# A change to a kernel

A Trainium2 kernel in raw Bass. Each change is traced through the code before it is run; then its result is given, and at the end why.

## The inputs

The reference program's inputs, by name, type and shape:

~~~text
x: float32 [8, 512, 1024]
ctx_2048: float32 [8, 512, 1024]
g_xattn: float32 [1]
g_ffn: float32 [1]
L0_xattn_time_decay: float32 [1024]
L0_xattn_time_first: float32 [1024]
L0_ffn_conv_w: float32 [1024, 2]
L0_ffn_Wq: float32 [1024, 512]
L0_ffn_Wk: float32 [1024, 512]
L0_ffn_Wv: float32 [1024, 1024]
L0_ffn_Wg: float32 [1024, 1024]
L0_ffn_router_w: float32 [16, 64, 2]
L0_ffn_Wout: float32 [1024, 1024]
~~~

## The kernel

This version passes the check below. Parts that the changes do not touch are left out, as marked.

~~~python
from contextlib import ExitStack
import concourse.bass as bass
from concourse import mybir
F32 = mybir.dt.float32
F16 = mybir.dt.float16
BF16 = mybir.dt.bfloat16
ALU = mybir.AluOpType
ACT = mybir.ActivationFunctionType
AX_X = mybir.AxisListType.X
AMAX = bass.bass_isa.ReduceOp.max
P = 128
NB = 8
TT = P // NB
SEG = TT + 1
C = 1024
KC = C // P
HALF = C // 2
H = 16
DK = 32
DV = 64
HG = 4
NG = H // HG
EPS = 1e-5
SHIFT = 40.0
U_MAX = 87.0
TINY = 1e-30
LN_BOUND = float(C) ** 0.5
HEAD_BOUND = float(DV) ** 0.5
W_TOP = 2.0 ** 14
H_TOP = 2.0 ** 15
G_TOP = 2.0 ** 14
UNITS = ("q", "k", "v0", "v1", "g0", "g1", "o0", "o1")
UQ, UK, UV, UG, UO = 0, 1, 2, 4, 6
def flamingo_layer(nc, x, ctxt, g_xattn, g_ffn, decay_cols, first_cols, conv_cols, w_q, w_k, w_v, w_g,
                   router, w_out, identity, causal, cos_rows, sin_rows, count_rows, head_rows, out):
    T = x.shape[1]
    N = T // TT
    LOOPED = (N - 3) // 3 * 3
# ... lines 39 to 43 left out
    with ExitStack() as ctx:
        def sb(name, shape, dt=F32):
            return ctx.enter_context(nc.sbuf_tensor(name, shape, dt))
        def bank(name):
            return ctx.enter_context(nc.psum_tensor(name, [P, HALF], F32))
        def sem(name):
            return ctx.enter_context(nc.semaphore(name))
        w_hi = sb("w_hi", [P, len(UNITS), KC, HALF], F16)
        w_lo = sb("w_lo", [P, len(UNITS), KC, HALF], F16)
        x_ring = sb("x_ring", [P, 3, C])
        vx = sb("vx", [P, C])
        ek = sb("ek", [P, C])
# ... lines 56 to 77 left out
        causal_m = sb("causal_m", [P, P])
# ... lines 79 to 84 left out
        def col(n):
            at[0] += n
            return small[:, at[0] - n:at[0]]
        dk = col(KC)
        eu = col(KC)
        cw0, cw1 = col(KC), col(KC)
        mx = col(len(UNITS) + 1)
        sw = col(len(UNITS) + 1)
        inv = col(len(UNITS))
# ... lines 94 to 100 left out
        ve1, ve2 = col(1), col(1)
        rs1, rs2 = col(1), col(1)
        nm1, nm2 = col(1), col(1)
        nb1, nb2 = col(1), col(1)
        delta = col(H)
        sgn = col(H)
        pr = col(H)
        coef = col(H)
        ctmp = col(H)
        osum = col(H)
        ossq = col(H)
        ftmp = col(H)
        fac = col(H)
        gmx = col(1)
        grc = col(1)
        gsc = col(1)
        usc = col(2)
        carry_b = sb("carry_b", [P, KC * NB])
        carry_a = sb("carry_a", [P, KC * NB])
        ps_t = (bank("ps_t0"), bank("ps_t1"))
        ps_g = (bank("ps_g0"), bank("ps_g1"))
        ps_s = (bank("ps_s0"), bank("ps_s1"))
        ps_o = (bank("ps_o0"), bank("ps_o1"))
        s_const, s_w = sem("const_loaded"), [sem(f"weight_loaded{n}") for n in range(4)]
        s_x, s_vl, s_store = sem("x_loaded"), sem("v_loaded"), sem("out_stored")
        s_cwmax, s_wsum, s_wall, s_wsc, s_whi, s_wlo = (sem(n) for n in
            ("conv_bound", "wsum_done", "wbound_all", "wscale_done", "whi_done", "wlo_done"))
        s_router, s_base = sem("router_loaded"), sem("base_done")
        s_ca, s_cv, s_cp = sem("const_act"), sem("const_dve"), sem("const_pool")
        s_etp, s_evp, s_yp, s_xnp = sem("ek_transposed"), sem("ev_transposed"), sem("y_transposed"), sem("xn_transposed")
        s_qp, s_kp, s_vp, s_gp, s_up = sem("q_proj"), sem("k_proj"), sem("v_proj"), sem("g_proj"), sem("out_proj")
        s_qtp, s_ktp, s_gtp = sem("q_transposed"), sem("k_transposed"), sem("gated_transposed")
        s_cump, s_sp, s_op = sem("cum_matmul"), sem("scores_matmul"), sem("o_matmul")
        s_bn1, s_ag1, s_rs1, s_nb1, s_e, s_ev = (sem(n) for n in
            ("bn1", "aggr1", "rstd1", "nbias1", "ek_done", "ev_done"))
        s_sega, s_segb = sem("seg_den_copied"), sem("seg_num_copied")
        s_fda, s_fdb = sem("first_den"), sem("first_num")
        s_sca, s_scb, s_sva, s_svb = sem("scan_den"), sem("scan_num"), sem("save_den"), sem("save_num")
        s_den, s_num, s_rec, s_y, s_x2 = (sem(n) for n in
            ("den_done", "num_done", "recip_done", "y_done", "x2_done"))
        s_bn2, s_ag2, s_rs2, s_nb2, s_xn = (sem(n) for n in
            ("bn2", "aggr2", "rstd2", "nbias2", "xn_done"))
        s_z, s_z2, s_pre, s_h, s_hhi, s_hlo = (sem(n) for n in
# ... lines 144 to 147 left out
        s_vr, s_dl = sem("v_router"), sem("delta_done")
        s_sgn, s_sv, s_th, s_pr, s_cum, s_cf = (sem(n) for n in
            ("sign_done", "signed_v", "tanh_done", "prob_done", "cum_done", "coef_done"))
        s_sm = sem("dve_small")
        s_qb, s_p, s_ob, s_o = sem("q_block"), sem("probs_done"), sem("o_part"), sem("o_done")
        s_os, s_oc, s_sq, s_ss = sem("o_sum"), sem("o_centred"), sem("o_square"), sem("o_var")
        s_os2 = sem("o_mean")
# ... lines 155 to 161 left out
        flat = "p u k n -> p (u k n)"
        stage = (w_hi[:, UO:UO + 2, :, :].rearrange(flat).bitcast(F32),
                 w_lo[:, UO:UO + 2, :, :].rearrange(flat).bitcast(F32), work[:, 0, :], work[:, 1, :])
        def wait_lo(eng, u):
            eng.wait_ge(s_wlo, u + 1)
        def unit(w, u):
            return w[:, u, :, :].rearrange("p k n -> p (k n)")
        def seg4(lo, hi):
            return seg[:, :].rearrange("p (c b t) -> p c t b", c=KC, b=NB)[:, :, lo:hi, :]
        seg_rows = seg[:, :].rearrange("p (s t) -> p s t", t=SEG)
        def tok(ap):
            return ap.rearrange("p (c t b) -> p c t b", t=TT, b=NB)
        def per_chunk(cols, lo, hi, n):
            return cols[:, lo:hi].rearrange("p (c o) -> p c o", o=1).to_broadcast([P, hi - lo, n])
        def per_head(cols, lo, hi, n):
            return cols[:, lo:hi].rearrange("p (h o) -> p h o", o=1).to_broadcast([P, hi - lo, n])
        def by_head(ap, d):
            return ap.rearrange("p (h d) -> p h d", d=d)
        def after(eng, s, value):
            if not isinstance(value, int) or value > 0:
                eng.wait_ge(s, value)
        def pipeline(eng, step):
            step(0, 0, True, True, True, False)
            with eng.Fori(1, LOOPED + 1, 3) as i:
                for r in range(3):
                    step(i + r, (1 + r) % 3, True, True, True, True)
            for i in range(LOOPED + 1, N - 2):
                step(i, i % 3, True, True, True, True)
            step(N - 2, (N - 2) % 3, True, True, False, True)
            step(N - 1, (N - 1) % 3, True, False, False, True)
            step(N, N % 3, False, False, False, True)
# ... lines 193 to 207 left out
        def _(sp):
            def load_x(j, slot):
                sp.dma_start(x_ring[:, slot, :], x_t[bass.ds(j * TT, TT), :, :]).then_inc(s_x, 16)
            def load_v(j):
                sp.dma_start(vx[:, :], v_t[bass.ds(j * TT, TT), :, :]).then_inc(s_vl, 16)
            def load_unit(u):
                if u >= 4:
                    sp.wait_ge(s_whi, u - 3)
                    wait_lo(sp, u - 4)
                sp.dma_start(stage[u % 4].rearrange("p (k n) -> p k n", k=KC),
                             w_src[u].rearrange("(k p) n -> p k n", p=P)).then_inc(s_w[u % 4], 16)
            load_x(0, 0)
            load_v(0)
# ... lines 221 to 235 left out
            load_unit(5)
            sp.wait_ge(s_xnp, 2)
            load_v(1)
            load_unit(6)
            load_unit(7)
            sp.wait_ge(s_base, 1)
            def step(i, slot, main, nxt, nxt2, prev):
                if prev:
                    after(sp, s_fin, 2 * i)
                    sp.dma_start(out_t[bass.ds((i - 1) * TT, TT), :, :], x_ring[:, (slot + 2) % 3, :])\
                      .then_inc(s_store, 16)
                if nxt2:
                    after(sp, s_store, 16 * i)
                    load_x(i + 2, (slot + 2) % 3)
                    after(sp, s_xnp, 2 * (i + 2))
                    load_v(i + 2)
            pipeline(sp, step)
            sp.wait_ge(s_store, 16 * N)
        @block.tensor
        def _(pe):
            def transposes(dst, src, s):
                for n in range(4):
                    last = nc.tensor.transpose(dst[:, n * P:(n + 1) * P], src[:, n * P:(n + 1) * P], ident[:, :])
                last.then_inc(s, 1)
            def project(dst, a_hi, a_lo, u, s, part=None):
                for kc in range(KC) if part is None else range(part * KC // 2, (part + 1) * KC // 2):
                    hi, lo = (a[:, kc * P:(kc + 1) * P] for a in (a_hi, a_lo))
                    nc.tensor.matmul(dst[:, :], hi, w_hi[:, u, kc, :], start=(kc == 0), stop=False)
                    nc.tensor.matmul(dst[:, :], hi, w_lo[:, u, kc, :], start=False, stop=False)
                    last = nc.tensor.matmul(dst[:, :], lo, w_hi[:, u, kc, :], start=False, stop=(kc == KC - 1))
                if part != 0:
                    last.then_inc(s, 1)
            def unit_ready(i, u):
                if isinstance(i, int) and i == 0:
                    pe.wait_ge(s_whi, u + 1)
                    wait_lo(pe, u)
            def step(i, slot, main, nxt, nxt2, prev):
                n, p = i + 1, i - 1
                if main:
                    unit_ready(i, UQ)
                    after(pe, s_hlo, 2 * i + 1)
                    after(pe, s_sg, 2 * i - 1)
                    project(ps_g[0], h_hi, h_lo, UQ, s_qp, 0)
                if nxt:
                    for g in range(2):
                        after(pe, s_e, n + 1)
                        after(pe, s_z, 2 * n)
                        after(pe, s_z2, 2 * n)
                        transposes(ps_t[g], ek[:, g * HALF:(g + 1) * HALF], s_etp)
                if main:
                    after(pe, s_hlo, 2 * (i + 1))
                    project(ps_g[0], h_hi, h_lo, UQ, s_qp, 1)
                    unit_ready(i, UK)
                    after(pe, s_sg, 2 * i)
                    project(ps_g[1], h_hi, h_lo, UK, s_kp, 0)
                if nxt:
                    for g in range(2):
                        after(pe, s_ev, n + 1)
                        after(pe, s_fda, 2 * n + g + 1)
                        transposes(ps_t[g], vx[:, g * HALF:(g + 1) * HALF], s_evp)
                if main:
                    project(ps_g[1], h_hi, h_lo, UK, s_kp, 1)
                    unit_ready(i, UV)
                    after(pe, s_q, i + 1)
                    project(ps_g[0], h_hi, h_lo, UV, s_vp)
                    for g in range(2):
                        after(pe, (s_rq, s_rk)[g], i + 1)
                        if nxt:
                            after(pe, s_fdb, 2 * n + g + 1)
                        elif g == 0:
                            after(pe, s_z, 2 * (i + 1))
                            after(pe, s_z2, 2 * (i + 1))
                        transposes(ps_t[g], (rot_q, rot_k)[g], (s_qtp, s_ktp)[g])
                    unit_ready(i, UV + 1)
                    after(pe, s_k, i + 1)
                    project(ps_g[1], h_hi, h_lo, UV + 1, s_vp, 0)
                if prev:
                    for g in range(2):
                        after(pe, s_gt, p + 1)
                        if main:
                            after(pe, (s_qt, s_kt)[g], i + 1)
                        else:
                            after(pe, s_gtlo, 2 * p)
                        transposes(ps_t[g], o_sb[:, g * HALF:(g + 1) * HALF], s_gtp)
                if main:
                    project(ps_g[1], h_hi, h_lo, UV + 1, s_vp, 1)
                if prev:
                    for g in range(2):
                        if main:
                            after(pe, s_vc, 2 * i + g + 1)
                        else:
                            after(pe, s_sg, 2 * p + g + 1)
                        for part in range(2):
                            if g == 0:
                                after(pe, s_gtlo, 2 * p + part + 1)
                            project(ps_g[g], gt_hi, gt_lo, UO + g, s_up, part)
                            if nxt and (g, part) == (0, 1):
                                y_transposes(n, p, prev)
                elif nxt:
                    y_transposes(n, p, prev)
                if main:
                    after(pe, s_sgn, i + 1)
                    after(pe, s_p, 4 * i)
                    nc.tensor.matmul(ps_s[0][:, 0:H], causal_m[:, :], sgn, start=True, stop=True)\
                      .then_inc(s_cump, 1)
                if nxt:
                    for g in range(2):
                        after(pe, s_xn, n + 1)
                        after(pe, s_x2, 2 * n + g + 1)
                        transposes(ps_t[g], vx[:, g * HALF:(g + 1) * HALF], s_xnp)
                if main:
                    for g in range(2):
                        unit_ready(i, UG + g)
                        if prev:
                            after(pe, s_fin, 2 * p + g + 1)
                        else:
                            after(pe, s_vc, 2 * i + g + 1)
                        for part in range(2):
                            project(ps_g[g], h_hi, h_lo, UG + g, s_gp, part)
                            if (g, part) == (0, 0):
                                scores(i, 0)
                                scores(i, 1)
                            elif (g, part) != (1, 1):
                                values(i, g)
                                scores(i, g + 2)
                    values(i, 2)
                    values(i, 3)
            def y_transposes(n, p, prev):
                for g in range(2):
                    after(pe, s_y, 2 * n + g + 1)
                    after(pe, s_fdb, 2 * n + g + 1)
                    if prev:
                        after(pe, s_gtlo, 2 * p + g + 1)
                    elif not isinstance(n, int) or n >= 1:
                        after(pe, (s_qt, s_kt)[g], n)
                    transposes(ps_t[g], fb[:, g * HALF:(g + 1) * HALF], s_yp)
            def scores(i, g):
                after(pe, s_qb, 4 * i + g + 1)
                after(pe, s_kt, i + 1)
                after(pe, s_p, 4 * i + g - 1)
                if g == 0:
                    after(pe, s_cum, i + 1)
                nc.tensor.matmul(ps_s[g % 2][:, :], k_sb[:, g * P:(g + 1) * P], q_blk[g % 2],
                                 start=True, stop=True).then_inc(s_sp, 1)
            def values(i, g):
                after(pe, s_p, 4 * i + g + 1)
                after(pe, s_sv, i + 1)
                after(pe, s_o, 4 * i + g - 1)
                for h in range(HG):
                    last = nc.tensor.matmul(ps_o[g % 2][:, h * P:(h + 1) * P], probs[g % 2][:, h * P:(h + 1) * P],
                                            v2[:, g * HG + h, :, :].rearrange("p s d -> p (s d)"),
                                            start=True, stop=True)
                last.then_inc(s_op, 1)
            pe.wait_ge(s_const, 16 * 7)
            step(-1, 2, False, True, True, False)
            pipeline(pe, step)
        @block.scalar
        def _(act):
            A = nc.scalar.activation
            act.wait_ge(s_const, 16 * 7)
            A(dk, dk, ACT.Exp).then_inc(s_ca, 1)
            act.wait_ge(s_ca, 1)
            A(dk, dk, ACT.Exp, scale=-1.0).then_inc(s_ca, 1)
            act.wait_ge(s_cv, 9)
            A(eu, eu, ACT.Exp).then_inc(s_ca, 1)
            A(tg, tg, ACT.Tanh).then_inc(s_ca, 1)
            A(delta[:, 0:KC], cw0, ACT.Abs).then_inc(s_ca, 1)
            A(sgn[:, 0:KC], cw1, ACT.Abs).then_inc(s_ca, 1)
            def bound_unit(u):
                act.wait_ge(s_w[u % 4], 16 * (u // 4 + 1))
                if u >= UO:
                    wait_lo(act, UG)
                A(unit(w_hi, u).bitcast(BF16), stage[u % 4], ACT.Abs, accum_out=mx[:, u:u + 1]).then_inc(s_wsum, 1)
            def split_unit(u):
                act.wait_ge(s_wsc, u + 1)
                A(unit(w_hi, u), stage[u % 4], ACT.Copy, scale=sw[:, u:u + 1]).then_inc(s_whi, 1)
            def exp_k(j, slot):
                act.wait_ge(s_nb1, j + 1)
                after(act, s_etp, 2 * j)
                A(ek[:, :], x_ring[:, slot, :], ACT.Exp, scale=rs1, bias=nb1).then_inc(s_e, 1)
            def fill_segments(j, ps_sem, carry, saved, free, free_at, done):
                after(act, free, free_at)
                after(act, saved, j)
                A(seg_rows[:, :, 0], carry[:, :], ACT.Copy).then_inc(done, 1)
                for g in range(2):
                    act.wait_ge(ps_sem, 2 * j + g + 1)
                    A(seg4(1, SEG)[:, g * 4:(g + 1) * 4, :, :], tok(ps_t[g][:, :]), ACT.Copy).then_inc(done, 1)
            def step(i, slot, main, nxt, nxt2, prev):
                n, p = i + 1, i - 1
                if nxt:
                    fill_denominator(n)
                if prev:
                    after(act, s_oc, p + 1)
                    after(act, s_sp, 4 * (p + 1))
                    A(squares, o_sb, ACT.Square).then_inc(s_sq, 1)
                if main:
                    if isinstance(i, int) and i == 0:
                        wait_lo(act, UO)
                        wait_lo(act, UO + 1)
                    act.wait_ge(s_qp, i + 1)
                    after(act, s_qb, 4 * i)
                    A(q_sb, ps_g[0][:, :], ACT.Silu, scale=inv[:, UQ:UQ + 1]).then_inc(s_q, 1)
                    if nxt:
                        fill_numerator(n)
                    act.wait_ge(s_kp, i + 1)
                    after(act, s_sp, 4 * i)
                    A(k_sb, ps_g[1][:, :], ACT.Copy, scale=inv[:, UK:UK + 1]).then_inc(s_k, 1)
                elif nxt:
                    fill_numerator(n)
                if main:
                    copy_v(i, 0)
                    act.wait_ge(s_qtp, i + 1)
                    A(q_sb, ps_t[0][:, :], ACT.Copy).then_inc(s_qt, 1)
                    act.wait_ge(s_ktp, i + 1)
                    A(k_sb, ps_t[1][:, :], ACT.Copy).then_inc(s_kt, 1)
                if prev:
                    for g in range(2):
                        act.wait_ge(s_gtp, 2 * p + g + 1)
                        act.wait_ge(s_ss, p + 1)
                        A(gt_hi[:, g * HALF:(g + 1) * HALF], ps_t[g][:, :], ACT.Copy).then_inc(s_gthi, 1)
                if main:
                    copy_v(i, 1)
                    act.wait_ge(s_dl, 2 * (i + 1))
                    after(act, s_cf, i)
                    A(pr, delta, ACT.Abs).then_inc(s_th, 1)
                    act.wait_ge(s_th, 2 * i + 1)
                    A(pr, pr, ACT.Tanh, scale=0.5).then_inc(s_th, 1)
                if nxt:
                    normed_x(n, (slot + 1) % 3)
                if main:
                    silu_gate(i, 0)
                if nxt:
                    silu_h(n)
                    split_h(n, 0)
                if main:
                    silu_gate(i, 1)
                if nxt:
                    split_h(n, 1)
                if nxt2:
                    exp_k(i + 2, (slot + 2) % 3)
            def fill_denominator(n):
                fill_segments(n, s_etp, carry_b, s_sva, s_pre, n, s_sega)
            def normed_x(n, slot):
                act.wait_ge(s_nb2, n + 1)
                act.wait_ge(s_evp, 2 * n + 2)
                A(vx[:, :], x_ring[:, slot, :], ACT.Identity, scale=rs2, bias=nb2).then_inc(s_xn, 1)
            def silu_h(n):
                act.wait_ge(s_pre, n + 1)
                A(fa[:, :], fa[:, :], ACT.Silu).then_inc(s_h, 1)
            def split_h(n, g):
                act.wait_ge(s_h, n + 1)
                after(act, s_gp, 2 * n)
                A(h_hi[:, g * HALF:(g + 1) * HALF], fa[:, g * HALF:(g + 1) * HALF], ACT.Copy,
                  scale=sw[:, len(UNITS):len(UNITS) + 1]).then_inc(s_hhi, 1)
            def fill_numerator(n):
                act.wait_ge(s_sva, n + 1)
                fill_segments(n, s_evp, carry_a, s_svb, s_den, n + 1, s_segb)
            def silu_gate(i, g):
                act.wait_ge(s_gp, 2 * i + g + 1)
                after(act, s_og, i)
                after(act, s_gm, i)
                A(sg[:, g * HALF:(g + 1) * HALF], ps_g[g][:, :], ACT.Silu,
                  scale=inv[:, UG + g:UG + g + 1]).then_inc(s_sg, 1)
            def copy_v(i, g):
                act.wait_ge(s_vp, 2 * i + g + 1)
                after(act, s_op, 4 * i)
                A(v2[:, g * 8:(g + 1) * 8, 0, :], by_head(ps_g[g][:, :], DV), ACT.Copy,
                  scale=inv[:, UV + g:UV + g + 1]).then_inc(s_vc, 1)
            exp_k(0, 0)
            fill_denominator(0)
            bound_unit(0)
            fill_numerator(0)
            bound_unit(1)
            split_unit(0)
            bound_unit(2)
            split_unit(1)
            bound_unit(3)
            split_unit(2)
            normed_x(0, 0)
            bound_unit(4)
            split_unit(3)
            silu_h(0)
            split_h(0, 0)
            split_h(0, 1)
            split_unit(4)
            bound_unit(5)
            split_unit(5)
            exp_k(1, 1)
            bound_unit(6)
            split_unit(6)
            bound_unit(7)
            split_unit(7)
            pipeline(act, step)
        @block.vector
        def _(dve):
            V = nc.vector
            U = len(UNITS)
            def scale_of(u, top, count):
                dve.wait_ge(s_wall, count)
                V.tensor_scalar(mx[:, u:u + 1], mx[:, u:u + 1], TINY, None, ALU.max).then_inc(s_sm, 1)
                dve.wait_ge(s_sm, 3 * count - 2)
                V.reciprocal(sw[:, u:u + 1], mx[:, u:u + 1]).then_inc(s_sm, 1)
                dve.wait_ge(s_sm, 3 * count - 1)
                V.tensor_scalar(sw[:, u:u + 1], sw[:, u:u + 1], top, None, ALU.mult).then_inc(s_sm, 1)
                dve.wait_ge(s_sm, 3 * count)
            def set_scale(u):
                scale_of(u, W_TOP, u + 2)
                V.tensor_scalar(inv[:, u:u + 1], mx[:, u:u + 1], mx[:, U:U + 1],
                                LN_BOUND / (W_TOP * H_TOP), ALU.mult, ALU.mult).then_inc(s_wsc, 1)
            def lo_unit(u):
                dve.wait_ge(s_whi, u + 1)
                if u >= UO:
                    wait_lo(dve, UG + 1)
                V.scalar_tensor_tensor(unit(w_lo, u), stage[u % 4], sw[:, u:u + 1], unit(w_hi, u),
                                       ALU.mult, ALU.subtract).then_inc(s_wlo, 1)
            def norm_stats(j, src, st, mv, s_bn, s_ag):
                after(dve, s_ag, j)
                for g in range(2):
                    last = V.bn_stats(st[:, 6 * g:6 * g + 6], src[:, g * HALF:(g + 1) * HALF])
                last.then_inc(s_bn, 1)
                dve.wait_ge(s_cv, 8)
                dve.wait_ge(s_bn, j + 1)
                V.bn_aggr(mv, st).then_inc(s_ag, 1)
            def recurrence_terms(n, done, dst, first):
                for g in range(2):
                    dve.wait_ge(done, 3 * n + g + 2)
                    V.tensor_tensor(dst[:, g * HALF:(g + 1) * HALF].rearrange("p (c n) -> p c n", n=P),
                                    ps_t[g][:, :].rearrange("p (c n) -> p c n", n=P),
                                    per_chunk(eu, 4 * g, 4 * g + 4, P), ALU.mult).then_inc(first, 1)
            def scan(n, scanned, carry, saved):
                V.tensor_tensor_scan(seg[:, :], decay[:, :], seg[:, :], 0.0, ALU.mult, ALU.add).then_inc(scanned, 1)
                dve.wait_ge(scanned, n + 1)
                V.tensor_copy(carry[:, :], seg_rows[:, :, TT]).then_inc(saved, 1)
                if isinstance(n, int) and n == 0:
                    V.tensor_copy(seg_rows[:, :, 0], seg_rows[:, :, 1]).then_inc(s_y0, 1)
                    dve.wait_ge(s_y0, 1 if carry is carry_b else 2)
            def add_state(dst, done):
                V.tensor_tensor(tok(dst), tok(dst), seg4(0, TT), ALU.add).then_inc(done, 1)
            def step(i, slot, main, nxt, nxt2, prev):
                n, p = i + 1, i - 1
                o_h = by_head(o_sb, DV)
                if prev:
                    dve.wait_ge(s_o, 4 * (p + 1))
                    after(dve, s_oc, p)
                    V.tensor_reduce(osum, o_h, AX_X, ALU.add).then_inc(s_os, 1)
                    dve.wait_ge(s_os, p + 1)
                    V.tensor_scalar(osum, osum, 1.0 / DV, None, ALU.mult).then_inc(s_os2, 1)
# ... lines 583 to 586 left out
                if prev:
                    dve.wait_ge(s_sq, p + 1)
                    V.tensor_reduce(ossq, by_head(squares, DV), AX_X, ALU.add).then_inc(s_ss, 1)
                if nxt:
                    denominator_add(n)
# ... lines 592 to 614 left out
                if main:
                    for g in range(2):
                        dve.wait_ge(s_vr, 2 * i + g + 1)
                        V.tensor_reduce(delta[:, g * 8:(g + 1) * 8], by_head(tmp[:, g * HALF:(g + 1) * HALF], DV),
                                        AX_X, ALU.add).then_inc(s_dl, 1)
                    dve.wait_ge(s_dl, 2 * (i + 1))
                    after(dve, s_sv, i)
                    V.tensor_scalar(sgn, delta, 0.0, 2.0, ALU.is_ge, ALU.mult).then_inc(s_ob, 1)
                    dve.wait_ge(s_ob, 5 * i + 1)
                    V.tensor_scalar(sgn, sgn, -1.0, None, ALU.add).then_inc(s_sgn, 1)
                if nxt:
                    residual(n, (slot + 1) % 3)
# ... lines 627 to 629 left out
                if main:
                    dve.wait_ge(s_cump, i + 1)
                    after(dve, s_cf, i)
                    V.tensor_tensor(ctmp, ps_s[0][:, 0:H], sgn, ALU.mult).then_inc(s_cum, 1)
                    dve.wait_ge(s_cum, i + 1)
                    V.tensor_scalar(ctmp, ctmp, cnt_c[:, :], None, ALU.add).then_inc(s_pr, 1)
# ... lines 636 to 667 left out
                if main:
                    head_out(i, 2)
                    head_out(i, 3)
            def final(p, g, slot):
                part = slice(g * HALF, (g + 1) * HALF)
                dve.wait_ge(s_up, 2 * p + g + 1)
                V.scalar_tensor_tensor(x_ring[:, slot, part], ps_g[g][:, :], usc[:, g:g + 1], x_ring[:, slot, part],
                                       ALU.mult, ALU.add).then_inc(s_fin, 1)
            def denominator_scan(n):
                after(dve, s_hlo, 2 * n)
                recurrence_terms(n, s_sega, fa, s_fda)
                scan(n, s_sca, carry_b, s_sva)
            def denominator_add(n):
                dve.wait_ge(s_fda, 2 * n + 2)
                add_state(fa, s_den)
            def numerator(n):
                after(dve, s_yp, 2 * n)
                recurrence_terms(n, s_segb, fb, s_fdb)
                scan(n, s_scb, carry_a, s_svb)
                dve.wait_ge(s_fdb, 2 * n + 2)
                add_state(fb, s_num)
            def recurrence_output(n, g):
                part = slice(g * HALF, (g + 1) * HALF)
                dve.wait_ge(s_den, n + 1)
                V.reciprocal(fa[:, part], fa[:, part]).then_inc(s_rec, 1)
                dve.wait_ge(s_num, n + 1)
                dve.wait_ge(s_rec, 2 * n + g + 1)
                V.tensor_tensor(fb[:, part], fb[:, part], fa[:, part], ALU.mult).then_inc(s_y, 1)
            def residual(n, slot):
                xs = x_ring[:, slot, :]
                for g in range(2):
                    dve.wait_ge(s_yp, 2 * n + g + 1)
                    part = slice(g * HALF, (g + 1) * HALF)
                    V.scalar_tensor_tensor(xs[:, part], ps_t[g][:, :], tg[:, 0:1], xs[:, part],
                                           ALU.mult, ALU.add).then_inc(s_x2, 1)
                dve.wait_ge(s_x2, 2 * (n + 1))
                norm_stats(n, xs, st2, mv2, s_bn2, s_ag2)
            def conv_sum(n):
                dve.wait_ge(s_z, 2 * (n + 1))
                dve.wait_ge(s_z2, 2 * (n + 1))
                V.tensor_tensor(tok(fa[:, :])[:, :, :, 1:NB], tok(fa[:, :])[:, :, :, 1:NB],
                                tok(seg[:, 0:C])[:, :, :, 0:NB - 1], ALU.add).then_inc(s_pre, 1)
            def h_low(n):
                for g in range(2):
                    dve.wait_ge(s_hhi, 2 * n + g + 1)
                    part = slice(g * HALF, (g + 1) * HALF)
                    V.scalar_tensor_tensor(h_lo[:, part], fa[:, part], sw[:, U:U + 1], h_hi[:, part],
                                           ALU.mult, ALU.subtract).then_inc(s_hlo, 1)
            def conv_products(n, g):
                dve.wait_ge(s_y, 2 * n + 2)
                dve.wait_ge(s_xnp, 2 * n + g + 1)
                V.tensor_tensor(fa[:, g * HALF:(g + 1) * HALF].rearrange("p (c n) -> p c n", n=P),
                                ps_t[g][:, :].rearrange("p (c n) -> p c n", n=P),
                                per_chunk(cw1, 4 * g, 4 * g + 4, P), ALU.mult).then_inc(s_z, 1)
                V.tensor_tensor(seg[:, g * HALF:(g + 1) * HALF].rearrange("p (c n) -> p c n", n=P),
                                ps_t[g][:, :].rearrange("p (c n) -> p c n", n=P),
                                per_chunk(cw0, 4 * g, 4 * g + 4, P), ALU.mult).then_inc(s_z2, 1)
            def mask(i, g):
                dve.wait_ge(s_sp, 4 * i + g + 1)
                after(dve, s_op, 4 * i + g - 1)
                if g < 2:
                    dve.wait_ge(s_ktp, i + 1)
                V.tensor_tensor(probs[g % 2].rearrange("p (h l) -> p h l", h=HG),
                                ps_s[g % 2][:, :].rearrange("p (h l) -> p h l", h=HG),
                                causal_m[:, :].rearrange("p (o l) -> p o l", o=1)
                                .to_broadcast([P, HG, P]), ALU.mult).then_inc(s_p, 1)
            def gate_scale(i):
                dve.wait_ge(s_sg, 2 * (i + 1))
                after(dve, s_us, i)
                V.tensor_reduce(gmx, sg, AX_X, ALU.max, apply_absolute_value=True).then_inc(s_gm, 1)
                dve.wait_ge(s_gm, i + 1)
                V.tensor_scalar(gmx, gmx, TINY, None, ALU.max).then_inc(s_gm2, 1)
                dve.wait_ge(s_gm2, i + 1)
                after(dve, s_gs, i)
# ... lines 742 to 745 left out
                V.tensor_scalar(gsc, grc, G_TOP / HEAD_BOUND, None, ALU.mult).then_inc(s_gs, 1)
            def first_norm(j, slot):
                dve.wait_ge(s_x, 16 * (j + 1))
                norm_stats(j, x_ring[:, slot, :], st1, mv1, s_bn1, s_ag1)
            def q_block(i, g):
                dve.wait_ge(s_qt, i + 1)
                after(dve, s_sp, 4 * i + g - 1)
                if g < 2:
                    after(dve, s_up, 2 * i)
                V.tensor_tensor(q_blk[g % 2].rearrange("p (h l) -> p h l", h=HG),
                                q_sb[:, g * P:(g + 1) * P].rearrange("p (o l) -> p o l", o=1)
                                .to_broadcast([P, HG, P]),
                                head_m[:, :].rearrange("p (h o) -> p h o", o=1).to_broadcast([P, HG, P]),
                                ALU.mult).then_inc(s_qb, 1)
            def head_out(i, g):
                dve.wait_ge(s_op, 4 * i + g + 1)
                after(dve, s_gtp, 2 * i)
                both = ps_o[g % 2][:, :].rearrange("p (h s d) -> p h s d", h=HG, s=2)
                part = by_head(tmp[:, g * HG * DV:(g + 1) * HG * DV], DV)
                V.tensor_tensor(part, both[:, :, 1, :], per_head(sgn, g * HG, (g + 1) * HG, DV), ALU.mult)\
                 .then_inc(s_ob, 1)
                dve.wait_ge(s_ob, 5 * i + g + 2)
                V.tensor_tensor(by_head(o_sb[:, g * HG * DV:(g + 1) * HG * DV], DV), both[:, :, 0, :], part,
                                ALU.add).then_inc(s_o, 1)
            for cols, value in ((nhalf, -0.5), (eps_c, EPS), (dv_c, 1.0 / DV), (shift1, -SHIFT), (shift2, 0.0)):
                V.memset(cols, value).then_inc(s_cv, 1)
            V.memset(carry_a[:, :], 0.0).then_inc(s_cv, 1)
            V.memset(carry_b[:, :], 0.0).then_inc(s_cv, 1)
            V.memset(decay[:, :], 0.0).then_inc(s_cv, 1)
            dve.wait_ge(s_const, 16 * 7)
            V.tensor_scalar(eu, eu, U_MAX, None, ALU.min).then_inc(s_cv, 1)
            first_norm(0, 0)
            dve.wait_ge(s_cv, 9)
            dve.wait_ge(s_ca, 6)
            V.tensor_copy(decay[:, :].rearrange("p (c b t) -> p c b t", c=KC, b=NB)[:, :, :, 1:SEG],
                          dk.rearrange("p (c o q) -> p c o q", o=1, q=1).to_broadcast([P, KC, NB, TT]))\
             .then_inc(s_cv, 1)
            V.tensor_tensor(delta[:, 0:KC], delta[:, 0:KC], sgn[:, 0:KC], ALU.add).then_inc(s_cv, 1)
            dve.wait_ge(s_cv, 11)
            V.tensor_reduce(mx[:, U:U + 1], delta[:, 0:KC], AX_X, ALU.max).then_inc(s_cwmax, 1)
            scale_of(U, H_TOP / LN_BOUND, 1)
            denominator_scan(0)
            denominator_add(0)
            numerator(0)
            set_scale(0)
            recurrence_output(0, 0)
            recurrence_output(0, 1)
            set_scale(1)
            lo_unit(0)
            residual(0, 0)
            set_scale(2)
            lo_unit(1)
            set_scale(3)
            conv_products(0, 0)
            conv_products(0, 1)
            conv_sum(0)
            first_norm(1, 1)
            set_scale(4)
            lo_unit(2)
            h_low(0)
            lo_unit(3)
            set_scale(5)
            lo_unit(4)
            dve.wait_ge(s_router, 16 * 7)
            V.tensor_tensor(router_d[:, :], router_d[:, :], x_ring[:, 2, :], ALU.subtract).then_inc(s_base, 1)
            lo_unit(5)
            set_scale(6)
            lo_unit(6)
            set_scale(7)
            for g in range(2):
                V.tensor_scalar(base[:, g:g + 1], mx[:, UO + g:UO + g + 1], tg[:, 1:2], 1.0 / W_TOP,
                                ALU.mult, ALU.mult).then_inc(s_base, 1)
            lo_unit(7)
            dve.wait_ge(s_base, 3)
            pipeline(dve, step)
        @block.gpsimd
        def _(pool):
            G = nc.gpsimd
            U = len(UNITS)
            def bound_all(u, s, count):
                pool.wait_ge(s, count)
                G.partition_all_reduce(mx[:, u:u + 1], mx[:, u:u + 1], P, AMAX).then_inc(s_wall, 1)
            def norm_scale(j, mv, ve, rs, nm, nb, shift, s_ag, s_rs, s_nb):
                pool.wait_ge(s_ag, j + 1)
                G.tensor_tensor(ve, mv[:, 1:2], eps_c[:, 0:1], ALU.add).then_inc(s_rs, 1)
                pool.wait_ge(s_rs, 3 * j + 1)
                G.tensor_tensor(rs, ve, nhalf[:, 0:1], ALU.pow).then_inc(s_rs, 1)
                pool.wait_ge(s_rs, 3 * j + 2)
                after(pool, s_nb, j)
                G.tensor_tensor(nm, mv[:, 0:1], rs, ALU.mult).then_inc(s_rs, 1)
                pool.wait_ge(s_rs, 3 * j + 3)
                G.tensor_tensor(nb, shift, nm, ALU.subtract).then_inc(s_nb, 1)
            def first_scale(j):
                norm_scale(j, mv1, ve1, rs1, nm1, nb1, shift1, s_ag1, s_rs1, s_nb1)
            def second_scale(j):
                norm_scale(j, mv2, ve2, rs2, nm2, nb2, shift2, s_ag2, s_rs2, s_nb2)
            def exp_kv(j):
                pool.wait_ge(s_e, j + 1)
                pool.wait_ge(s_vl, 16 * (j + 1))
                G.tensor_tensor(vx[:, :], vx[:, :], ek[:, :], ALU.mult).then_inc(s_ev, 1)
            def head_factors(p):
                pool.wait_ge(s_ss, p + 1)
                pool.wait_ge(s_cf, p + 1)
                G.tensor_tensor(ftmp, coef, coef, ALU.mult).then_inc(s_fp, 1)
                pool.wait_ge(s_fp, 6 * p + 1)
                G.tensor_tensor(ftmp, ftmp, ossq, ALU.mult).then_inc(s_fp, 1)
                pool.wait_ge(s_fp, 6 * p + 2)
                G.tensor_tensor(ftmp, ftmp, dv_c, ALU.mult).then_inc(s_fp, 1)
                pool.wait_ge(s_fp, 6 * p + 3)
                G.tensor_tensor(ftmp, ftmp, eps_c, ALU.add).then_inc(s_fp, 1)
                pool.wait_ge(s_fp, 6 * p + 4)
                G.tensor_tensor(fac, ftmp, nhalf, ALU.pow).then_inc(s_fp, 1)
                pool.wait_ge(s_fp, 6 * p + 5)
                G.tensor_tensor(fac, fac, coef, ALU.mult).then_inc(s_fp, 1)
                pool.wait_ge(s_fp, 6 * p + 6)
                pool.wait_ge(s_gs, p + 1)
                G.tensor_tensor(fac, fac, gsc.to_broadcast([P, H]), ALU.mult).then_inc(s_f, 1)
            def step(i, slot, main, nxt, nxt2, prev):
                n, p = i + 1, i - 1
                if prev:
                    pool.wait_ge(s_sq, p + 1)
                    pool.wait_ge(s_sg, 2 * (p + 1))
                    G.tensor_tensor(o_sb, o_sb, sg, ALU.mult).then_inc(s_og, 1)
                if prev:
                    head_factors(p)
                if main:
                    pool.wait_ge(s_k, i + 1)
                    after(pool, s_op, 4 * i)
# ... lines 874 to 877 left out
                    for g in range(2):
                        pool.wait_ge(s_vc, 2 * i + g + 1)
                        G.tensor_tensor(by_head(tmp[:, g * HALF:(g + 1) * HALF], DV), v2[:, g * 8:(g + 1) * 8, 0, :],
                                        by_head(router_d[:, g * HALF:(g + 1) * HALF], DV), ALU.mult)\
                         .then_inc(s_vr, 1)
                if nxt:
                    second_scale(n)
                if main:
                    pool.wait_ge(s_sgn, i + 1)
                    G.tensor_tensor(v2[:, :, 1, :], v2[:, :, 0, :], per_head(sgn, 0, H, DV), ALU.mult)\
                     .then_inc(s_sv, 1)
                if nxt2:
                    first_scale(i + 2)
                if nxt2:
                    exp_kv(i + 2)
            pool.wait_ge(s_cv, 8)
            first_scale(0)
            bound_all(U, s_cwmax, 1)
            exp_kv(0)
            for u in range(4):
                bound_all(u, s_wsum, u + 1)
            second_scale(0)
            bound_all(4, s_wsum, 5)
            first_scale(1)
            bound_all(5, s_wsum, 6)
            exp_kv(1)
            bound_all(6, s_wsum, 7)
            bound_all(7, s_wsum, 8)
            pool.wait_ge(s_router, 16 * 7)
            pool.wait_ge(s_base, 1)
            pipeline(pool, step)
_INPUTS = ("x", "ctx_2048", "g_xattn", "g_ffn", "decay", "first", "conv", "wq", "wk", "wv", "wg", "router", "wout",
           "identity", "causal", "cos", "sin", "count", "heads")
def _shape_constants():
    import numpy as np
    f = np.float32
    t, b = np.arange(P) // NB, np.arange(P) % NB
    inv_freq = (f(1.0) / f(10000.0) ** (np.arange(0, DK, 2, dtype=f) / f(DK))).astype(f)
    angle = b.astype(f)[:, None] * inv_freq[None, :]
    cos, sin = np.cos(angle).astype(f), np.sin(angle).astype(f)
    return {
        "identity": np.eye(P, dtype=f),
        "causal": ((t[:, None] == t[None, :]) & (b[:, None] <= b[None, :])).astype(f),
# ... lines 921 to 925 left out
def kernel(**inputs):
# ... lines 927 to 930 left out
    layout = {
        "x": a["x"], "ctx_2048": a["ctx_2048"],
        "g_xattn": a["g_xattn"].reshape(1, 1), "g_ffn": a["g_ffn"].reshape(1, 1),
        "decay": a["L0_xattn_time_decay"].reshape(KC, P).T, "first": a["L0_xattn_time_first"].reshape(KC, P).T,
        "conv": a["L0_ffn_conv_w"].reshape(KC, P, 2).transpose(2, 1, 0),
        "wq": a["L0_ffn_Wq"], "wk": a["L0_ffn_Wk"], "wv": a["L0_ffn_Wv"], "wg": a["L0_ffn_Wg"],
        "router": a["L0_ffn_router_w"].reshape(C, 2).T, "wout": a["L0_ffn_Wout"],
# ... lines 938 to 941 left out
    for name in _INPUTS:
        arr = np.ascontiguousarray(layout[name])
        arrays[f"in_{name}"] = arr
        args.append(nc.dram_tensor(f"in_{name}", arr.shape, mybir.dt.from_np(arr.dtype), kind="ExternalInput").ap())
    out = nc.dram_tensor("out", a["x"].shape, F32, kind="ExternalOutput").ap()
# ... lines 947 to 950 left out
~~~

## The check

Each version is built for the chip and then run in the instruction-level simulator with its race detector on. The run must end, and the outputs must be finite and agree with the reference within bounds. A version can fail by a data race, a semaphore race, a deadlock, NaN or inf, wrong values, a read of memory that it has not written, or a refusal by the build. The simulator fills memory that was never written with NaN and refuses most reads of bytes that still belong to an earlier tile. The race detector takes semaphore waits and drains, with what follows from them, as order. Queue order serves between TensorE's matmuls and transposes, except in the row-tile case below; on another engine it does not order a compute instruction's write after an earlier compute instruction's read, whatever the distance. It also counts as data races, when nothing orders them, two engines on one PSUM bank and 32-partition quadrant, reads included; two matmuls from different row tiles of one tiling mode into one bank and quadrant; and two Pool instructions in which different Q7 cores both read or both write the same 16 partitions, the cores being counted from each operand's start partition. A wait on an engine's compute instruction covers its earlier compute instructions. Most reads of SBUF or PSUM bytes last written under another tensor's name are refused, padding included.

## Change 1, to the kernel above

~~~diff
--- before.py
+++ after.py
@@ -123,8 +123,8 @@
         ps_o = (bank("ps_o0"), bank("ps_o1"))
         s_const, s_w = sem("const_loaded"), [sem(f"weight_loaded{n}") for n in range(4)]
         s_x, s_vl, s_store = sem("x_loaded"), sem("v_loaded"), sem("out_stored")
-        s_cwmax, s_wsum, s_wall, s_wsc, s_whi, s_wlo = (sem(n) for n in
-            ("conv_bound", "wsum_done", "wbound_all", "wscale_done", "whi_done", "wlo_done"))
+        s_max, s_wsum, s_wall, s_wsc, s_whi, s_wlo = (sem(n) for n in
+            ("max_done", "wsum_done", "wbound_all", "wscale_done", "whi_done", "wlo_done"))
         s_router, s_base = sem("router_loaded"), sem("base_done")
         s_ca, s_cv, s_cp = sem("const_act"), sem("const_dve"), sem("const_pool")
         s_etp, s_evp, s_yp, s_xnp = sem("ek_transposed"), sem("ev_transposed"), sem("y_transposed"), sem("xn_transposed")
@@ -278,7 +278,7 @@
                     project(ps_g[0], h_hi, h_lo, UQ, s_qp, 0)
                 if nxt:
                     for g in range(2):
-                        after(pe, s_e, n + 1)
+                        after(pe, s_e, 2 * n + g + 1)
                         after(pe, s_z, 2 * n)
                         after(pe, s_z2, 2 * n)
                         transposes(ps_t[g], ek[:, g * HALF:(g + 1) * HALF], s_etp)
@@ -333,16 +333,10 @@
                                 y_transposes(n, p, prev)
                 elif nxt:
                     y_transposes(n, p, prev)
-                if main:
-                    after(pe, s_sgn, i + 1)
-                    after(pe, s_p, 4 * i)
-                    nc.tensor.matmul(ps_s[0][:, 0:H], causal_m[:, :], sgn, start=True, stop=True)\
-                      .then_inc(s_cump, 1)
-                if nxt:
-                    for g in range(2):
-                        after(pe, s_xn, n + 1)
-                        after(pe, s_x2, 2 * n + g + 1)
-                        transposes(ps_t[g], vx[:, g * HALF:(g + 1) * HALF], s_xnp)
+                if main and prev:
+                    sign_sums(i)
+                if nxt and (prev or not main):
+                    xn_transposes(n)
                 if main:
                     for g in range(2):
                         unit_ready(i, UG + g)
@@ -353,13 +347,29 @@
                         for part in range(2):
                             project(ps_g[g], h_hi, h_lo, UG + g, s_gp, part)
                             if (g, part) == (0, 0):
-                                scores(i, 0)
-                                scores(i, 1)
+                                if prev:
+                                    scores(i, 0)
+                                    scores(i, 1)
+                                else:
+                                    sign_sums(i)
                             elif (g, part) != (1, 1):
+                                if (g, part) == (0, 1) and not prev:
+                                    scores(i, 0)
+                                    scores(i, 1)
+                                    xn_transposes(n)
                                 values(i, g)
                                 scores(i, g + 2)
                     values(i, 2)
                     values(i, 3)
+            def sign_sums(i):
+                after(pe, s_sgn, i + 1)
+                after(pe, s_p, 4 * i)
+                nc.tensor.matmul(ps_s[0][:, 0:H], causal_m[:, :], sgn, start=True, stop=True).then_inc(s_cump, 1)
+            def xn_transposes(n):
+                for g in range(2):
+                    after(pe, s_xn, 2 * n + g + 1)
+                    after(pe, s_x2, 2 * n + g + 1)
+                    transposes(ps_t[g], vx[:, g * HALF:(g + 1) * HALF], s_xnp)
             def y_transposes(n, p, prev):
                 for g in range(2):
                     after(pe, s_y, 2 * n + g + 1)
@@ -412,7 +422,9 @@
             def exp_k(j, slot):
                 act.wait_ge(s_nb1, j + 1)
                 after(act, s_etp, 2 * j)
-                A(ek[:, :], x_ring[:, slot, :], ACT.Exp, scale=rs1, bias=nb1).then_inc(s_e, 1)
+                for g in range(2):
+                    part = slice(g * HALF, (g + 1) * HALF)
+                    A(ek[:, part], x_ring[:, slot, part], ACT.Exp, scale=rs1, bias=nb1).then_inc(s_e, 1)
             def fill_segments(j, ps_sem, carry, saved, free, free_at, done):
                 after(act, free, free_at)
                 after(act, saved, j)
@@ -478,7 +490,9 @@
             def normed_x(n, slot):
                 act.wait_ge(s_nb2, n + 1)
                 act.wait_ge(s_evp, 2 * n + 2)
-                A(vx[:, :], x_ring[:, slot, :], ACT.Identity, scale=rs2, bias=nb2).then_inc(s_xn, 1)
+                for g in range(2):
+                    part = slice(g * HALF, (g + 1) * HALF)
+                    A(vx[:, part], x_ring[:, slot, part], ACT.Identity, scale=rs2, bias=nb2).then_inc(s_xn, 1)
             def silu_h(n):
                 act.wait_ge(s_pre, n + 1)
                 A(fa[:, :], fa[:, :], ACT.Silu).then_inc(s_h, 1)
@@ -523,7 +537,6 @@
             exp_k(1, 1)
             bound_unit(6)
             split_unit(6)
-            bound_unit(7)
             split_unit(7)
             pipeline(act, step)
         @block.vector
@@ -782,7 +795,7 @@
              .then_inc(s_cv, 1)
             V.tensor_tensor(delta[:, 0:KC], delta[:, 0:KC], sgn[:, 0:KC], ALU.add).then_inc(s_cv, 1)
             dve.wait_ge(s_cv, 11)
-            V.tensor_reduce(mx[:, U:U + 1], delta[:, 0:KC], AX_X, ALU.max).then_inc(s_cwmax, 1)
+            V.tensor_reduce(mx[:, U:U + 1], delta[:, 0:KC], AX_X, ALU.max).then_inc(s_max, 1)
             scale_of(U, H_TOP / LN_BOUND, 1)
             denominator_scan(0)
             denominator_add(0)
@@ -810,6 +823,9 @@
             V.tensor_tensor(router_d[:, :], router_d[:, :], x_ring[:, 2, :], ALU.subtract).then_inc(s_base, 1)
             lo_unit(5)
             set_scale(6)
+            dve.wait_ge(s_w[(U - 1) % 4], 32)
+            V.tensor_reduce(mx[:, U - 1:U], stage[(U - 1) % 4], AX_X, ALU.max,
+                            apply_absolute_value=True).then_inc(s_max, 1)
             lo_unit(6)
             set_scale(7)
             for g in range(2):
@@ -840,7 +856,7 @@
             def second_scale(j):
                 norm_scale(j, mv2, ve2, rs2, nm2, nb2, shift2, s_ag2, s_rs2, s_nb2)
             def exp_kv(j):
-                pool.wait_ge(s_e, j + 1)
+                pool.wait_ge(s_e, 2 * (j + 1))
                 pool.wait_ge(s_vl, 16 * (j + 1))
                 G.tensor_tensor(vx[:, :], vx[:, :], ek[:, :], ALU.mult).then_inc(s_ev, 1)
             def head_factors(p):
@@ -892,7 +908,7 @@
                     exp_kv(i + 2)
             pool.wait_ge(s_cv, 8)
             first_scale(0)
-            bound_all(U, s_cwmax, 1)
+            bound_all(U, s_max, 1)
             exp_kv(0)
             for u in range(4):
                 bound_all(u, s_wsum, u + 1)
@@ -902,7 +918,7 @@
             bound_all(5, s_wsum, 6)
             exp_kv(1)
             bound_all(6, s_wsum, 7)
-            bound_all(7, s_wsum, 8)
+            bound_all(U - 1, s_max, 2)
             pool.wait_ge(s_router, 16 * 7)
             pool.wait_ge(s_base, 1)
             pipeline(pool, step)
~~~

### Trace

1. The hunks in order.
- Names: `s_cwmax` becomes `s_max`.
- PE ek transposes wait `s_e` at `2 * n + g + 1`.
- PE step: `sign_sums` and `xn_transposes` stay in place when `prev` holds. In step 0 they move inside the UG loop, and scores 0 and 1 move from after (0,0) to after (0,1).
- New helpers `sign_sums` and `xn_transposes`, the latter waiting `s_xn` at `2 * n + g + 1`.
- ACT `exp_k` writes ek in two halves, two `s_e` increments.
- ACT `normed_x` writes vx in two halves, two `s_xn` increments.
- ACT prologue: `bound_unit(7)` removed.
- DVE: conv bound increments `s_max`; a new abs-max `tensor_reduce` of `stage[3]` into `mx[:, 7:8]` follows `set_scale(6)`.
- Pool: `exp_kv` waits `s_e` at `2 * (j + 1)`; `bound_all(U, s_max, 1)` and `bound_all(U - 1, s_max, 2)`.

2. Counts of `s_e`. `exp_k(0)` gives 1 and 2, `exp_k(1)` gives 3 and 4. PE at step -1 (n=0) waits 1 and 2; at step 0 (n=1) 3 and 4; in a middle trip n=5, 11 and 12; at n=N-1, 2N-1 and 2N. `exp_k` runs for j=0 to N-1, total 2N. Pool waits 2, 4, up to 2N. Each value has one producer, ACT. PE half g reads `ek[:, g*HALF:...]`, exactly the half that increment covers.

3. Can `exp_k(j)` overwrite ek while Pool still reads it in `exp_kv(j-1)`? `exp_k(i+2)` follows `normed_x(i+1)` on ACT, which waits `s_evp` at `2 * n + 2`. PE issued those transposes after `s_ev` at n+1, so Pool's read is finished. `exp_k(1, 1)` comes after `normed_x(0, 0)` likewise. PE's reads are covered by `after(act, s_etp, 2 * j)`.

4. Is rs1 or nb1 rewritten under the second Exp half? `first_scale(j)` on Pool comes after `exp_kv(j-1)`, which waited `s_e` at 2j, both halves. For rs2/nb2, `second_scale(n)` waits `s_ag2`, which follows `s_yp` of n. PE issues `y_transposes(n)` after `xn_transposes(n-1)`, whose g=1 waited `s_xn` at 2n. With the moved block: xn(0) runs in step -1 (`not main`), y(1) in step 0; xn(1) in step 0, y(2) in step 1. The chain survives.

5. Counts of `s_xn`: `normed_x(0)` gives 1, 2 and `normed_x(1)` 3, 4. PE waits 1, 2, then 3, 4, then 2n+1, 2n+2. ACT writing vx half 1 while PE reads half 0 touches disjoint columns. The next vx load on SP waits `s_xnp` at `2 * (i + 2)`, i.e. after both transposes.

6. x_ring: `residual(n)` writes the slot that `exp_k(n)` read. It waits `s_yp`, which depends on `s_y`, `s_den`, `s_sega`, `s_etp` at 2n+2 and so `s_e` at 2n+2. Both halves are read by then.

7. Step 0 on PE, now: UG part 0, `sign_sums(0)`, UG part 1 (`s_gp`=1), scores(0,0), scores(0,1), `xn_transposes(1)`, values(0,0), scores(0,2), UG+1 part 0, values(0,1), scores(0,3), UG+1 part 1 (`s_gp`=2), values 2 and 3. Each piece appears once. Steps with `prev` keep the old sequence; step -1 has `main` False and runs only xn.

8. Does step 0 deadlock? UG part 0 needs `s_whi` 5, `s_wlo` 5 and `s_vc` 1, all before anything dependent on sign sums. `sign_sums` needs `s_sgn` 1, produced by DVE before `residual(1)`. DVE then waits `s_cump` 1, supplied after one half projection. scores(0,0) needs `s_qb` 1, `s_kt` 1, `s_cum` 1; `s_p` thresholds are -1 and 0, so no mask is needed. `xn_transposes(1)` needs `s_xn` 3 and 4: ACT `normed_x(1)` waits `s_nb2` 2 (Pool, after residual) and `s_evp` 4, neither behind scores. ACT then waits `s_gp` 1, already issued ahead of scores, and `s_pre` 2, which needs `s_xnp` 4. `split_h(1, 0)` waits `s_gp` 2, reached after values(0,1), which needs masks 0 and 1.

9. Remaining question: does DVE place `q_block(i, 0)` and `q_block(i, 1)` ahead of `conv_products(n, 0)`? If it waited for `s_xnp` 3 first, PE would sit at `s_qb` 1. Those calls are in left-out lines of DVE's `step` (627 to 629 and 636 to 667), so this stays open. Masks ahead of or behind the products both work, since scores 0 and 1 precede xn and xn needs no mask. No printed line makes a cycle.

10. PSUM in the moved part. ps_t[g] before xn(1) holds y(1), and `s_x2` at 3 and 4 shows DVE has read it. ps_s[0] takes the sign sums, DVE reads it, `s_cum` 1 gates scores(0,0). ps_g[0] is free by `s_vc` 1. `h_hi` is overwritten only after `s_gp` 2, i.e. after the last gate projection.

11. Removed `bound_unit(7)` took away ACT's waits `s_w[3]` at 32 and `wait_lo(act, UG)`. `split_unit(7)` reads `stage[3]` after `s_wsc` 8; DVE gave that after its own `dve.wait_ge(s_w[(U - 1) % 4], 32)`, so arrival follows transitively. It writes w_hi unit 7, which overlays `stage[0]` (unit 4): `bound_unit(6)` still waits `s_wlo` 5 on ACT. The old bf16 scratch in w_hi unit 7 has no other reader.

12. New reduce: `stage[3]` is `work[:, 1, :]`, fp32, 4096 columns; output `mx[:, 7:8]` is [P,1]. It is an SBUF to SBUF DVE reduction with the same abs option that `gate_scale` uses. `s_w[3]` is 16 from unit 3 and 32 from unit 7. SP's `load_unit(7)` waits `s_whi` 4 and `s_wlo` 4, both supplied before the DVE wait. It also sits behind `s_xnp` 2 from step -1, unaffected.

13. Chain for unit 7: DVE `s_max` 2, Pool's ninth `s_wall`, `set_scale(7)` waits `s_wall` 9. Pool reaches it after `bound_all(6)`, fed by `s_wsum` 7 from ACT's `bound_unit(6)`; `set_scale(6)` waits `s_wall` 8, already past. ACT's `split_unit(6)` needs `s_wsc` 7 and lets `lo_unit(6)` proceed. No circle. `s_max` has only DVE increments, 1 then 2. The printed waits never ask `s_wsum` for 8.

14. Values: `mx[7]` was a row sum of absolutes and is now the largest absolute. `sw` = 2^14 / mx keeps every scaled weight at or below 16384, inside fp16; the low part stays small. `base` multiplies by the same mx, so the scale cancels. Products reach about 2^14 * 2^14 * 1024 = 2^38, safe in fp32 PSUM. Precision improves if anything.

15. Weighing: counts, handoffs and numbers all close. The riskiest new access is `split_unit(7)` reading `stage[3]` without its own load wait, closed by `act.wait_ge(s_wsc, u + 1)` behind DVE's `s_w` wait at 32. The only residual risk is the unseen DVE order in step 0, a possible hang. The forecast is a pass.

Verdict before the run: it passes the check (chance of passing: 88 in 100).

### Result

The version passed the check.

## Why change 1 passed

A near version deadlocked:

~~~text
DeadlockException: Deadlock detected!
simulate(): machine quiescent with 5 timeline(s) still parked — deadlock:
  The program has branches, so an instruction said to be still to come may never run.
  Core 0: PE is stuck at I-2907 (EventSemaphore, just before kernel.py:258): xn_done (Sem157) is 64 and must be >= 67. Everything found on this core that adds to it has run; ACT I-3492 (Activation, kernel.py:495) is the last in program order.
  Core 0: SP is stuck at I-5795 (EventSemaphore, just after kernel.py:245): barrier_Pool_Activation_PE_DVE_SP_release (Sem97) is 0 and must be >= 1. PL I-5798 (EventSemaphore) would add 4, but comes 1 instruction after I-5797, where PL is stuck.
[cut]
~~~

From that version to this one:

~~~diff
--- before.py
+++ after.py
@@ -336,5 +336,5 @@
                 if main and prev:
                     sign_sums(i)
-                if nxt and prev or not main:
+                if nxt and (prev or not main):
                     xn_transposes(n)
                 if main:
~~~

The moved block could most easily have broken in the last pipeline step. `step(N, N % 3, False, False, False, True)` has `main` and `nxt` False and `prev` True. The old code ran the vx transposes under `if nxt:`, so nothing ran there. The new guard `if nxt and (prev or not main):` keeps `nxt` as a condition of both cases, so step N again issues none, while step -1 and every step with `nxt` and `prev` do. Step 0 is served inside the UG loop.

The near version has `if nxt and prev or not main:`. Python binds `and` tighter, so `not main` alone lets step N in. There n = N + 1, and `after(pe, s_xn, 2 * n + g + 1)` asks 2N + 3 at g = 0. The message shows 67 required and 64 present, so N = 32: `normed_x` runs for tiles 0 to 31 with two increments each, 64 in all, and everything that adds to `xn_done` has run. PE never finishes; SP is left at the closing barrier.

The deciding rule comes from the code: each wait needs an increment that is really issued. The message confirms it. That other hidden orders hold is shown only by the pass in the simulator; a chip was not run.

The trace in hindsight. The forecast was right. Steps 2, 5 and 8 carry it: two increments per tile match the waits, and step 0's new order has no printed cycle.

Step 7 is false in "step -1 has `main` False and runs only xn": its `nxt` is True, so it also runs the ek, ev and y transposes. Step 7 also covers the tail with "Steps with `prev` keep the old sequence" without evaluating the guard at step N, where the near version fails.

Step 9 rested on left-out lines of DVE's `step`; the pass settles that doubt, since no hang occurred in step 0. Step 14's cancelling of the scale rests partly on the left-out lines that form `usc`.

To carry over. When a block's guard is rewritten in a software-pipelined step, evaluate the new condition, with Python's precedence, for every flag set including the drain step, and compare the highest count waited for with the total increments issued.
